# A change to a kernel

A Trainium2 kernel in raw Bass. Each change is traced through the code before it is run; then its result is given, and at the end why.

## The inputs

The reference program's inputs, by name, type and shape:

~~~text
x: float32 [2, 1024, 256]
ctx_1024: float32 [2, 77, 256]
fside_BxS2_0: float32 [2, 77]
g_xattn: float32 [1]
g_ffn: float32 [1]
L0_xattn_Wq: float32 [256, 1024]
L0_xattn_Wk: float32 [256, 1024]
L0_xattn_Wv: float32 [256, 1024]
L0_xattn_Wo: float32 [1024, 256]
L0_ffn_wr: float32 [256, 8]
L0_ffn_br: float32 [8]
L0_ffn_w1: float32 [8, 256, 1024]
L0_ffn_b1: float32 [8, 1024]
L0_ffn_w2: float32 [8, 1024, 256]
L0_ffn_b2: float32 [8, 256]
~~~

## The kernel

This version passes the check below. Parts that the changes do not touch are left out, as marked.

~~~python
import concourse.bass as bass
from concourse import mybir
from contextlib import ExitStack
F32 = mybir.dt.float32
F16 = mybir.dt.float16
BF16 = mybir.dt.bfloat16
I32 = mybir.dt.int32
U32 = mybir.dt.uint32
ALU = mybir.AluOpType
ACT = mybir.ActivationFunctionType
X_AXIS = mybir.AxisListType.X
P = 128
EPS = 1e-5
def gated_cross_attention_then_routed_ffn(nc, x, ctx_in, ind, g_attn, g_ffn, wq, wk, wv, wo,
                                          wr, br, w1, b1, w2, b2, out):
    B, NQ, D = x.shape
    KEYS = ctx_in.shape[1]
    HD = 64
    H = wq.shape[1] // HD
    NE, _, F = w1.shape
    DK = D // P
    FC = F // P
    PAIRS = H // 2
    HK = H * KEYS
    KC = -(-HK // P)
    HKP = KC * P
    T = B * NQ // P
    assert B == 2 and D == 256 and T == 16 and F == 1024 and NE == 8
    HPB = 512 // KEYS
    BANKS = [(h0, min(HPB, H - h0)) for h0 in range(0, H, HPB)]
    NB = len(BANKS)
    PPB = HPB // 2
    SC_A = 64.0
    SC_P = 1024.0
    SC_VW = 16.0
    SC_W1 = 64.0
    SC_W2 = 256.0
    NTOK = B * NQ
    CAP = NTOK + P
    NT = (NTOK + NE * (P - 1)) // P
    ROWS = 4
    RW = D + 4
    PAD_ID = 4095.0
    rowbuf = nc.dram_tensor("rowbuf", (NE * CAP + P, RW), F32, kind="Internal").ap()
    PK = 2 * KEYS
    spans = [[(a, c * P - a * PK) for a in range(PAIRS) if -P < c * P - a * PK < PK] for c in range(KC)]
    OFF = -min(o for chunk in spans for _, o in chunk)
    WID = OFF + P + max(o for chunk in spans for _, o in chunk)
    outf = out.rearrange("b n d -> (b n) d")
    FLAG = 5
    ctx = ExitStack()
    with ctx:
        def sb(name, shape, dt):
            return ctx.enter_context(nc.sbuf_tensor(name, shape, dt))
        def sem(name):
            return ctx.enter_context(nc.semaphore(name))
        WE = 2 * F
        WALL = sb("WALL", [P, NE, 4, WE], F16)
        wflat = WALL[:, :, :, :].rearrange("p e q n -> p (e q n)")
        EXP = 4 * WE
        def early(expert, n, off=0):
            a = expert * EXP + 2 * off
            return wflat[:, a:a + 2 * n].bitcast(F32)
        NBD = PAIRS * B * 2 * KEYS
# ... lines 65 to 71 left out
        wk_s = early(4, DK * H * HD).rearrange("p (k n) -> p k n", k=DK)
# ... lines 73 to 102 left out
        rstd1 = sb("rstd1", [P, T], F32)
        nhalf = sb("nhalf", [P, T], F32)
        bst1 = sb("bst1", [P, T, 6], F32)
        bst = sb("bst", [P, 6], F32)
# ... lines 107 to 125 left out
        jrow = sb("jrow", [P, NT, NE], F32)
        ecap = sb("ecap", [P, NE], F32)
        tA = sb("tA", [P, NT * NE], F32)
        tB = sb("tB", [P, NT * NE], F32)
        nt_e = sb("nt_e", [P, NE], F32)
        cum_e = sb("cum_e", [P, NE], F32)
        ej = sb("ej", [P, NT], F32)
        sj = sb("sj", [P, NT], F32)
        kj = sb("kj", [P, NT], F32)
        vj = sb("vj", [P, NT], F32)
        etab = sb("etab", [P, NT], I32)
        rtab = sb("rtab", [P, NT], I32)
        ptab = sb("ptab", [P, NE], I32)
        ppos = sb("ppos", [P, NE], I32)
        lane = sb("lane", [P, 1], F32)
        GROUP = 4
        DIGITS = GROUP + 2
        QP = -(-(NT + FLAG) // GROUP)
        assert NE ** DIGITS < 2 ** 24
        epad = sb("epad", [P, GROUP * QP + DIGITS], F32)
        qacc = sb("qacc", [P, 2, QP], F32)
        qtab = sb("qtab", [P, QP], I32)
        sc1 = ctx.enter_context(nc.sbuf_tensor("padrow", [P, RW], F32))
        inner = ExitStack()
        def sbi(name, shape, dt):
            return inner.enter_context(nc.sbuf_tensor(name, shape, dt))
        xth = sbi("xth", [P, DK, T * P], F16)
# ... lines 153 to 171 left out
        yb = sbi("yb", [P, D], F32)
        yt = sbi("yt", [P, D], F32)
        yo = sbi("yo", [P, 2, D], F32)
        inner.close()
        ps = [ctx.enter_context(nc.psum_tensor(f"ps{i}", [P, 512], F32)) for i in range(8)]
        S = ps[0:NB]
        PT = ps[3:6]
        O = ps[6]
        R = ps[7]
        RT, RS, RP = R[:, 0:D], R[:, D:D + NE], O[:, D:D + NE]
        CPB = 4
        PTB = [(c0, min(CPB, KC - c0)) for c0 in range(0, KC, CPB)]
        ld_ctx, ld_wk, ld_wv, ld_wq, ld_wo = (sem(n) for n in ("ld_ctx", "ld_wk", "ld_wv", "ld_wq", "ld_wo"))
        ld_x = [sem("ld_x0"), sem("ld_x1")]
        ld_small = sem("ld_small")
        ld_b1 = sem("ld_b1")
        consts = sem("consts")
        passed = sem("passed")
        const_id = sem("const_id")
        bd_zero = sem("bd_zero")
        filled = sem("filled")
        act_out = sem("act_out")
        dve_out = sem("dve_out")
        gate_ok = sem("gate_ok")
        vsc_ok = sem("vsc_ok")
# ... lines 197 to 237 left out
        s_ct = sem("s_ct")
        row_free = [sem(f"row_free{r}") for r in range(ROWS)]
        ld_xr = [sem("ld_xr0"), sem("ld_xr1")]
        w_in = [sem("w_in0"), sem("w_in1")]
        w_hi = sem("w_hi")
        w_lo = sem("w_lo")
        pad0 = sem("pad0")
        padded = sem("padded")
        pool_padded = sem("pool_padded")
        ld_b2 = sem("ld_b2")
        tab = sem("tab")
        tabs_ok = sem("tabs_ok")
        n_ok = sem("n_ok")
        ld_ra = [sem("ld_ra0"), sem("ld_ra1")]
        ld_rb = [sem("ld_rb0"), sem("ld_rb1")]
        f_xn = sem("f_xn")
        f_xt = sem("f_xt")
        f_xh = sem("f_xh")
        f_xl = sem("f_xl")
        f_h = sem("f_h")
        f_ge = sem("f_ge")
        f_hh = sem("f_hh")
        f_hl = sem("f_hl")
        f_y = sem("f_y")
        f_t1 = sem("f_t1")
# ... lines 263 to 267 left out
        NCONSTS = 13
        def wait(eng, s, v):
            if not isinstance(v, int) or v > 0:
                eng.wait_ge(s, v)
        def wait_apart(eng, s, v):
            wait(eng, s, v)
            eng.sem_inc(passed, 1)
        LAG = 4
        PEEL = 8
        def steps(eng, body):
            for s in range(PEEL):
                body(s, s % ROWS)
            with eng.Fori(PEEL // ROWS, T // ROWS) as q:
                for r in range(ROWS):
                    body(ROWS * q + r, r)
            for s in range(T, T + LAG):
                body(s, s % ROWS)
        VWF = KC // 2
        VW_STEPS = {0: range(0, 3), 1: range(3, VWF)}
        def vw_parts(s):
            return [(B - 1, i, i, ps[6 + i % 2]) for i in VW_STEPS.get(s, ())] if isinstance(s, int) else []
        def vw_at(i, b):
            return [v[:, b, 2 * i:2 * i + 2, :].rearrange("p c d -> p (c d)") for v in (vwh, vwl)]
        def has(s, lag):
            return not isinstance(s, int) or 0 <= s - lag < T
        FPEEL = 12
        def fsteps(eng, body):
            for s in range(FPEEL):
                body(s, s % GROUP)
            with eng.Fori(FPEEL // GROUP, NT // GROUP) as q:
                for r in range(GROUP):
                    body(GROUP * q + r, r)
            for s in range(NT - NT % GROUP, NT + FLAG):
                body(s, s % GROUP)
        PAD_SPLIT = (3, 6)
        FIRST = 4
        def fhas(s, lag):
            return not isinstance(s, int) or 0 <= s - lag < NT
        NP = 2 * NE
        AT_STEP = {1: 0, 2: 1, 3: 2, 4: 3, 16: 4, 17: 5, 18: 6, 19: 7}
        BETWEEN = range(len(AT_STEP), len(AT_STEP) + 0)
        AT_FSTEP = {p - BETWEEN.stop + 3: p for p in range(BETWEEN.stop, NP)}
        assert max(AT_FSTEP) < FPEEL
        def load_piece(p):
            if p >= 2:
                nc.sync.wait_ge(w_hi, p - 1)
                nc.sync.wait_ge(w_lo, p - 1)
            if p % 2 == 0:
                src, dst = w1[p // 2].rearrange("(k p) n -> p k n", p=P), stage[:, 0, :].rearrange(
                    "p (k n) -> p k n", k=DK)
            else:
                src, dst = w2[p // 2].rearrange("(c p) d -> p c d", p=P), stage[:, 1, :].rearrange(
                    "p (c d) -> p c d", c=FC)
            nc.sync.dma_start(dst, src).then_inc(w_in[p % 2], 16)
        def halves(p):
            place = WALL[:, p // 2, 2 * (p % 2):2 * (p % 2) + 2, :].rearrange("p q n -> p (q n)")
            if p % 2 == 0:
                return place[:, 0:WE], place[:, WE:2 * WE], stage[:, 0, :]
            place = place.rearrange("p (c q d) -> p c q d", q=2, d=D)
            return place[:, :, 0, :], place[:, :, 1, :], stage[:, 1, :].rearrange("p (c d) -> p c d", d=D)
        def high_of_piece(p):
            nc.scalar.wait_ge(w_in[p % 2], 16 * (p // 2 + 1))
            hi, _, src = halves(p)
            nc.scalar.activation(hi, src, ACT.Copy, scale=(SC_W1, SC_W2)[p % 2]).then_inc(w_hi, 1)
        def low_of_piece(p):
            nc.vector.wait_ge(w_hi, p + 1)
            hi, lo, src = halves(p)
            nc.vector.scalar_tensor_tensor(lo, src, (SC_W1, SC_W2)[p % 2], hi, ALU.mult, ALU.subtract)\
                .then_inc(w_lo, 1)
        fills = [("ctxT", 0, "D")]
        fills += [("k", g, "D") for g in range(NB)]
        fills += [("wqT", g, "AD"[g % 2]) for g in range(4)]
        fills += [("b1", 0, "D")]
        fills += [("a", (b, k, g), "D") for b in range(B) for k in range(DK) for g in range(NB)]
        fills += [("v", g, "D") for g in range(NB)]
        fills += [("x", g, "D") for g in range(T // 2)]
        fills += [("vw", (b, i), "D") for b in range(B - 1) for i in range(KC // 2)]
        released = []
        n_rel = {"A": 0, "D": 0}
        for kind, _, who in fills:
            n_rel[who] += 1
            released.append((who, n_rel[who]))
        hi_done = sem("hi_done")
        his = {}
        for n, (kind, _, _) in enumerate(fills):
            if kind in ("a", "x", "vw"):
                his[n] = len(his) + 1
        of_kind = {}
        for n, (kind, arg, _) in enumerate(fills):
            of_kind.setdefault(kind, []).append(n)
        LN1_AT = (of_kind["a"][5], of_kind["a"][11])
        def emptied(eng, n):
            who, v = released[n]
            eng.wait_ge(act_out if who == "A" else dve_out, v)
        def all_emptied(eng, kind):
            for who in "AD":
                v = max([released[n][1] for n in of_kind[kind] if released[n][0] == who], default=0)
                if v:
                    eng.wait_ge(act_out if who == "A" else dve_out, v)
        @block.sync
        def _(sp):
            sp.dma_start(ctx_s[:, :, :], ctx_in.rearrange("b k d -> k b d")).then_inc(ld_ctx, 16)
            sp.dma_start(wk_s, wk.rearrange("(k p) n -> p k n", p=P)).then_inc(ld_wk, 16)
            xv = x.rearrange("b (n p) d -> p n b d", p=P)
            xa = xall.rearrange("p (n b) d -> p n b d", b=B)
            sp.dma_start(wq_s, wq.rearrange("(k p) n -> p k n", p=P)).then_inc(ld_wq, 16)
            for i in range(2):
                for b in range(B):
                    sp.dma_start(xa[:, i * T // 4:(i + 1) * T // 4, b, :],
                                 xv[:, i * T // 4:(i + 1) * T // 4, b, :]).then_inc(ld_x[i], 16)
            sp.dma_start(wv_s, wv.rearrange("(k p) n -> p k n", p=P)).then_inc(ld_wv, 16)
            sp.dma_start(wo_s, wo.rearrange("(a p) d -> p a d", p=P)).then_inc(ld_wo, 16)
            sp.wait_ge(filled, len(fills))
            for p in range(BETWEEN.start):
                load_piece(p)
            sp.wait_ge(pad0, 1)
            sp.dma_start(rowbuf[NE * CAP:NE * CAP + P, :], sc1[:, :]).then_inc(padded, 16)
            sp.wait_ge(tabs_ok, 1)
            with sp.Fori(0, PAD_SPLIT[0]) as e:
                r = sp.value_load(ptab[0:1, bass.ds(e, 1)], min_val=0, max_val=NE * CAP)
                sp.dma_start(rowbuf[bass.ds(r, P), :], sc1[:, :]).then_inc(padded, 16)
            for p in BETWEEN:
                load_piece(p)
            sp.wait_ge(padded, 16 * (PAD_SPLIT[1] + 1))
            sp.wait_ge(pool_padded, 16 * (NE - PAD_SPLIT[1]))
            for i in range(ROWS):
                sp.wait_ge(row_free[i], 16 * (T // ROWS))
            def load_rows(t, buf, sems):
                r = sp.value_load(rtab[0:1, bass.ds(t, 1)], min_val=0, max_val=NE * CAP)
                sp.dma_start(buf, rowbuf[bass.ds(r, P), :]).then_inc(sems, 16)
            for t in range(FIRST):
                wait(sp, f_xn, t - 1)
                load_rows(t, ra[:, t % 2, :], ld_ra[t % 2])
            sp.wait_ge(s_pv, T)
            sp.dma_start(b2t[:, :, :].rearrange("p e d -> p (e d)"),
                         b2.rearrange("e d -> (e d)").unsqueeze(0).to_broadcast([P, NE * D])).then_inc(ld_b2, 16)
            for p in range(BETWEEN.stop, BETWEEN.stop + 2):
                load_piece(p)
            def fbody(s, quad):
                par = quad % 2
                if not isinstance(s, int) or FIRST <= s + 1 < NT:
                    wait(sp, f_xn, s)
                    load_rows(s + 1, ra[:, 1 - par, :], ld_ra[1 - par])
                if fhas(s, 4):
                    t = s - 4
                    wait(sp, f_yo, t - 1)
                    wait(sp, f_id, t - 1)
                    load_rows(t, rb[:, par, :], ld_rb[par])
                if isinstance(s, int) and s in AT_FSTEP and AT_FSTEP[s] + 2 < NP:
                    load_piece(AT_FSTEP[s] + 2)
            fsteps(sp, fbody)
        @block.gpsimd
        def _(pool):
# ... lines 421 to 431 left out
            pool.memset(seen[:, :], 0.0).then_inc(consts, 1)
            pool.memset(nhalf[:, :], -0.5).then_inc(consts, 1)
            pool.memset(epad[:, :], 0.0).then_inc(consts, 1)
            iota = lambda dst, pattern, base, cm: pool.iota(
# ... lines 436 to 439 left out
            iota(jrow[:, :, :], [[1, NT], [0, NE]], 0, 0)
            iota(ecap[:, :], [[CAP, NE]], 0, 0)
            iota(lane[:, :], [[0, 1]], 0, 1)
            for r in range(ROWS):
                pool.iota(row[:, r, D + 2:D + 3], [[0, 1]], base=(r % B) * NQ + (r // B - ROWS // B) * P,
# ... lines 445 to 452 left out
            pool.wait_ge(ln1_ve, 1)
            pool.tensor_tensor(rstd1[:, 0:T // 2], rstd1[:, 0:T // 2], nhalf[:, 0:T // 2], ALU.pow)\
                .then_inc(ln1_rs, 1)
            pool.wait_ge(ln1_ve, 2)
            pool.tensor_tensor(rstd1[:, T // 2:T], rstd1[:, T // 2:T], nhalf[:, T // 2:T], ALU.pow)\
                .then_inc(ln1_rs, 1)
            def body(s, quad):
                par = quad % 2
                if has(s, 3):
                    pool.wait_ge(s_ve, s - 3 + 1)
                    pool.tensor_tensor(row[:, (quad + 1) % ROWS, D:D + 1], ve2[:, :], nhalf[:, 0:1], ALU.pow).then_inc(s_rs, 1)
                if has(s, 0):
                    pool.wait_ge(s_rz, s + 1)
                    pv = probs[:, par, 0:HK].rearrange("p (h k) -> p h k", h=H)
                    pool.tensor_tensor(pv, pv, rz[:, par, :].unsqueeze(2).to_broadcast([P, H, KEYS]),
                                       ALU.mult).then_inc(s_nm, 1)
                if has(s, 4):
                    wait_apart(pool, s_po, s - 4 + 1)
                    pool.indirect_dma_start(rowbuf[:, :], bass.IndirectOffsetOnAxis(pos[:, quad, :], 0),
                                            row[:, quad, :], None).then_inc(row_free[quad], 16)
            steps(pool, body)
            pool.wait_ge(tabs_ok, 1)
            for e in range(PAD_SPLIT[1], NE):
                pool.indirect_dma_start(rowbuf[:, :], bass.IndirectOffsetOnAxis(ppos[:, e:e + 1], 0),
                                        sc1[:, :], None).then_inc(pool_padded, 16)
            def fbody(s, quad):
                par = quad % 2
                if fhas(s, 2):
                    t = s - 2
                    pool.wait_ge(f_hh, t + 1)
                    wait(pool, f_y, t - 1)
                    pool.tensor_tensor(hl[:, par, :, :], hid[:, par, :, :], hh[:, par, :, :],
                                       ALU.subtract).then_inc(f_hl, 1)
                if fhas(s, 5):
                    pool.wait_ge(f_id, s - 5 + 1)
                    pool.wait_ge(f_yo, s - 5 + 1)
                    pool.sem_inc(passed, 1)
                    pool.indirect_dma_start(outf[:, :], bass.IndirectOffsetOnAxis(ids[:, 1 - par, :], 0),
                                            yo[:, 1 - par, :], None, bounds_check=NTOK - 1,
                                            oob_is_err=False).then_inc(f_sc[1 - par], 16)
# ... lines 493 to 496 left out
        def _(act):
# ... lines 498 to 505 left out
            act.activation(gates[:, 2:4], gates[:, 0:2], ACT.Tanh).then_inc(gate_ok, 1)
            for n, (kind, arg, who) in enumerate(fills):
                bank = ps[n % 8]
                if kind == "k" or kind == "v":
                    pass
                elif kind == "wqT" and who == "A":
                    act.wait_ge(filled, n + 1)
                    act.activation(wqT[:, 2 * arg:2 * arg + 2, :].rearrange("p a d -> p (a d)"),
                                   bank[:, :], ACT.Copy).then_inc(act_out, 1)
                elif kind == "a":
                    b, k, g = arg
                    h0, nh = BANKS[g]
                    act.wait_ge(filled, n + 1)
                    act.activation(ah[:, b, k, h0 * KEYS:(h0 + nh) * KEYS], bank[:, 0:nh * KEYS],
                                   ACT.Copy, scale=SC_A / HD ** 0.5).then_inc(hi_done, 1)
                elif kind == "x":
                    act.wait_ge(filled, n + 1)
                    act.activation(xth[:, :, 2 * arg * P:(2 * arg + 2) * P],
                                   bank[:, :].rearrange("p (k m) -> p k m", k=DK), ACT.Copy).then_inc(hi_done, 1)
                elif kind == "vw":
                    b, i = arg
                    act.wait_ge(filled, n + 1)
                    act.activation(vwh[:, b, 2 * i:2 * i + 2, :].rearrange("p c d -> p (c d)"), bank[:, :],
                                   ACT.Copy).then_inc(hi_done, 1)
                for half, at in enumerate(LN1_AT):
                    if n == at:
                        act.wait_ge(ln1_nr, half + 1)
# ... lines 533 to 535 left out
            def body(s, quad):
                par = quad % 2
                if has(s, 0):
                    wait(act, s_pt, NB * (s - 1))
                    wait(act, s_rz, s - 1)
                    for g, (h0, nh) in enumerate(BANKS):
                        act.wait_ge(s_nb, NB * s + g + 1)
                        for h in range(h0, h0 + nh):
# ... lines 544 to 547 left out
                        ins.then_inc(s_ex, 1)
                        for b, i, n, bank in vw_parts(s)[g:(g + 1 if g < NB - 1 else VWF)]:
                            act.wait_ge(vw_full, n + 1)
                            act.activation(vw_at(i, b)[0], bank[:, :], ACT.Copy).then_inc(vw_hi, 1)
                if has(s, 2):
                    t = s - 2
                    wait(act, s_x2, t - 1)
                    bt = par
                    if isinstance(s, int):
                        src = x[bt, (t // 2) * P:(t // 2 + 1) * P, :]
                    else:
                        src = x[bt, bass.ds((t - bt) * (P // 2), P), :]
                    act.dma_start(xr[:, par, :], src).then_inc(ld_xr[par], 16)
                if has(s, 1):
                    t = s - 1
                    wait(act, s_pv, t - 1)
                    for g, (c0, n) in enumerate(PTB):
                        act.wait_ge(s_pt, NB * t + g + 1)
                        act.activation(pth[:, 1 - par, c0:c0 + n, :].rearrange("p c m -> p (c m)"),
                                       PT[g][:, 0:n * P], ACT.Copy, scale=SC_P).then_inc(s_ph, 1)
                if isinstance(s, int) and s in AT_STEP and s < T:
                    high_of_piece(AT_STEP[s])
                if has(s, 3):
                    act.wait_ge(s_t2, s - 3 + 1)
                    wait(act, s_ro, s - 3)
                    act.activation(xt2[:, :, :].rearrange("p k m -> p (k m)"), RT, ACT.Copy).then_inc(s_tc, 1)
                if isinstance(s, int) and s in AT_STEP and s >= T:
                    if s == T:
                        act.wait_ge(s_sc, NB * T)
                        act.wait_ge(s_pt, NB * T)
                    high_of_piece(AT_STEP[s])
            steps(act, body)
            act.wait_ge(pad0, 1)
            act.wait_ge(tabs_ok, 1)
            with act.Fori(*PAD_SPLIT) as e:
                r = act.value_load(ptab[0:1, bass.ds(e, 1)], min_val=0, max_val=NE * CAP)
                act.dma_start(rowbuf[bass.ds(r, P), :], sc1[:, :]).then_inc(padded, 16)
            for p in BETWEEN:
                high_of_piece(p)
            def fbody(s, quad):
                par = quad % 2
                if fhas(s, 1):
                    t = s - 1
                    act.wait_ge(f_xt, t + 1)
                    wait(act, f_h, 2 * (t - 1))
                    act.activation(fxh[:, 1 - par, :, :].rearrange("p k m -> p (k m)"), ps[1 - par][:, 0:D],
                                   ACT.Copy).then_inc(f_xh, 1)
                if fhas(s, 2):
                    t = s - 2
                    e = act.value_load(etab[0:1, bass.ds(t, 1)], min_val=0, max_val=NE - 1)
                    wait(act, f_hl, t - 1)
                    for g in range(2):
                        act.wait_ge(f_h, 2 * t + g + 1)
                        for c in range(FC // 2):
                            cc = g * FC // 2 + c
                            ins = act.activation(hid[:, par, cc, :], ps[2 + 2 * par + g][:, c * P:(c + 1) * P],
                                                 ACT.Gelu, bias=b1c[:, bass.ds(e * FC + cc, 1)],
                                                 scale=1.0 / SC_W1)
                        ins.then_inc(f_ge, 1)
                if isinstance(s, int) and s in AT_FSTEP:
                    high_of_piece(AT_FSTEP[s])
            fsteps(act, fbody)
        @block.tensor
        def _(pe):
            pe.wait_ge(consts, NCONSTS)
            for n, (kind, arg, who) in enumerate(fills):
                bank = ps[n % 8]
                if n >= 8:
                    emptied(pe, n - 8)
                if kind == "ctxT":
                    pe.wait_ge(ld_ctx, 16)
                    for k in range(DK):
                        for b in range(B):
                            c = (k * B + b) * KEYS
                            ins = pe.transpose(bank[:, c:c + KEYS], ctx_s[:, b, k * P:(k + 1) * P],
                                               ident[0:KEYS, 0:KEYS])
                elif kind in "kv":
                    if arg == 0:
                        emptied(pe, of_kind["ctxT"][0])
                        pe.wait_ge(ld_wk if kind == "k" else ld_wv, 16)
                    w = wk_s if kind == "k" else wv_s
                    pairs = range(arg * PPB, min((arg + 1) * PPB, PAIRS))
                    for i, a in enumerate(pairs):
                        for k in range(DK):
                            ins = pe.matmul(bank[:, i * B * KEYS:(i + 1) * B * KEYS],
                                            w[:, k, a * P:(a + 1) * P], ctxT[:, k, :],
                                            start=(k == 0), stop=(k == DK - 1))
                elif kind == "wqT":
                    if arg == 0:
                        pe.wait_ge(ld_wq, 16)
                    for i in range(2):
                        for k in range(DK):
                            a = 2 * arg + i
                            ins = pe.transpose(bank[:, (i * DK + k) * P:(i * DK + k + 1) * P],
                                               wq_s[:, k, a * P:(a + 1) * P], ident[:, :])
                elif kind == "b1":
                    pe.wait_ge(ld_b1, 16)
                    ins = pe.transpose(bank[:, 0:NE * FC], b1r[:, :], ident[0:NE * FC, 0:NE * FC])
                elif kind == "a":
                    b, k, g = arg
                    if n == of_kind["a"][0]:
                        all_emptied(pe, "wqT")
                        all_emptied(pe, "k")
                    for i, a in enumerate(range(g * PPB, min((g + 1) * PPB, PAIRS))):
                        ins = pe.matmul(bank[:, i * 2 * KEYS:(i + 1) * 2 * KEYS], wqT[:, a, k * P:(k + 1) * P],
                                        kbd[:, a, b, :, :].rearrange("p j k -> p (j k)"), start=True, stop=True)
                elif kind == "x":
                    pe.wait_ge(ln1_xn, 2 * arg + 2)
                    for k in range(DK):
                        for i in range(2):
                            ins = pe.transpose(bank[:, (k * 2 + i) * P:(k * 2 + i + 1) * P],
                                               xn[:, 2 * arg + i, k * P:(k + 1) * P], ident[:, :])
                elif kind == "vw":
                    b, a = arg
                    if n == of_kind["vw"][0]:
                        all_emptied(pe, "v")
                        pe.wait_ge(ld_wo, 16)
                    for j in range(2):
                        chunk = spans[2 * a + j]
                        for i, (pair, o) in enumerate(chunk):
                            ins = pe.matmul(bank[:, j * D:(j + 1) * D], vb[b][:, pair, OFF + o:OFF + o + P],
                                            wo_s[:, pair, :], start=(i == 0), stop=(i == len(chunk) - 1))
# ... lines 670 to 672 left out
            def router(s):
                if has(s, 4):
                    t = s - 4
                    pe.wait_ge(s_tc, t + 1)
                    for k in range(DK):
                        ins = pe.matmul(RS, xt2[:, k, :], wr_s[:, k, :], start=(k == 0), stop=(k == DK - 1))
                    ins.then_inc(s_ro, 1)
            def body(s, quad):
# ... lines 681 to 726 left out
                if has(s, 4):
                    t = s - 4
                    pe.wait_ge(s_oh, t + 1)
                    pe.matmul(RP, upper[:, :], onehot[:, :], start=True, stop=False)
                    pe.matmul(RP, ones[:, :], seen[:, :], start=False, stop=True).then_inc(s_px, 1)
                if has(s, 3):
                    t = s - 3
# ... lines 734 to 738 left out
            pe.wait_ge(s_ct, T)
            pe.matmul(RP, ones[:, :], seen[:, :], start=True, stop=True).then_inc(n_ok, 1)
            pe.wait_ge(tabs_ok, 1)
            packed = [None]
            def part_of(e, at, n):
                return wflat[:, at:at + (NE - 1) * EXP + n][:, bass.ds(e * EXP, n)]
            def fbody(s, quad):
                par = quad % 2
                if quad == 0:
                    group = s // GROUP
                    packed[0] = pe.value_load(qtab[0:1, bass.ds(group, 1)], min_val=0,
                                              max_val=NE ** DIGITS - 1)
                def e_of(digit):
                    return packed[0] // NE ** digit % NE
                if fhas(s, 1):
                    t = s - 1
                    pe.wait_ge(f_xn, t + 1)
                    wait(pe, f_xl, t - 1)
                    for k in range(DK):
                        ins = pe.transpose(ps[1 - par][:, k * P:(k + 1) * P], xnf[:, 1 - par, k * P:(k + 1) * P],
                                           ident[:, :])
                    ins.then_inc(f_xt, 1)
                if fhas(s, 4):
                    t = s - 4
                    e_out = e_of(quad)
                    if isinstance(s, int) and s < FPEEL:
                        pe.wait_ge(w_lo, 2 * e_out + 2)
                    pe.wait_ge(f_hl, t + 1)
                    wait(pe, f_yo, t - 1)
                if fhas(s, 2):
                    t = s - 2
                    e_in = e_of(2 + quad)
                    if isinstance(s, int) and s < FPEEL:
                        pe.wait_ge(w_lo, 2 * e_in + 1)
                    pe.wait_ge(f_xl, t + 1)
                    wait(pe, f_ge, 2 * (t - 1))
                for c in range(FC):
                    if fhas(s, 2):
                        hb = ps[2 + 2 * par + c // (FC // 2)]
                        dst = hb[:, (c % (FC // 2)) * P:(c % (FC // 2) + 1) * P]
                        for k in range(DK):
                            for i, (q, r) in enumerate(((0, fxh), (0, fxl), (1, fxh))):
                                ins = pe.matmul(dst, part_of(e_in, q * WE + k * F + c * P, P),
                                                r[:, par, k, :],
                                                start=(k == 0 and i == 0), stop=(k == DK - 1 and i == 2))
                        if c % (FC // 2) == FC // 2 - 1:
                            ins.then_inc(f_h, 1)
                    if fhas(s, 4):
                        at = 2 * WE + c * 2 * D
                        wide = (ps[6 + par][:, :], hh[:, par, c, :], 2 * D)
                        narrow = (ps[6 + par][:, 0:D], hl[:, par, c, :], D)
                        for i, (dst, l, n) in enumerate((wide, narrow) if c < FC - 1 else (narrow, wide)):
                            ins = pe.matmul(dst, l, part_of(e_out, at, n), start=(c == 0 and i == 0),
                                            stop=(c == FC - 1 and i == 1))
                        if c == FC - 1:
                            ins.then_inc(f_y, 1)
                if isinstance(s, int) and s == FPEEL - 1:
                    pe.wait_ge(w_lo, NP)
            fsteps(pe, fbody)
        @block.vector
        def _(dve):
# ... lines 800 to 853 left out
            def statistics(half):
                h = slice(half * T // 2, (half + 1) * T // 2)
                dve.wait_ge(ld_x[half], 32)
                for t in range(h.start, h.stop):
                    dve.bn_stats(bst1[:, t, :], xall[:, t, :]).then_inc(ln1_st, 1)
                for t in range(h.start, h.stop):
                    dve.wait_ge(ln1_st, t + 1)
                    dve.bn_aggr(mv[:, t, :], bst1[:, t, :]).then_inc(ln1_mv, 1)
                dve.wait_ge(ln1_mv, h.stop)
                dve.tensor_scalar(rstd1[:, h], mv[:, h, 1], EPS, None, ALU.add).then_inc(ln1_ve, 1)
            def shift(half):
                h = slice(half * T // 2, (half + 1) * T // 2)
                dve.wait_ge(ln1_rs, half + 1)
                dve.scalar_tensor_tensor(nmr1[:, h], mv[:, h, 0], -1.0, rstd1[:, h], ALU.mult, ALU.mult)\
                    .then_inc(ln1_nr, 1)
            statistics(0)
            dve.wait_ge(gate_ok, 1)
            dve.tensor_scalar(vsc[:, :, :].rearrange("p b k -> p (b k)"), ind_b[:, :], gates[:, 2:3], SC_VW,
                              ALU.mult, ALU.mult).then_inc(vsc_ok, 1)
            for i, n in enumerate(of_kind["a"]):
                if i == 2:
# ... lines 875 to 885 left out
            def body(s, quad):
                par = quad % 2
                t3, t4, other, r3 = s - 3, s - 4, 1 - par, (quad + 1) % ROWS
                def largest(g):
                    h0, nh = BANKS[g]
                    dve.wait_ge(s_sc, NB * s + g + 1)
                    dve.tensor_reduce(mx[:, h0:h0 + nh],
                                      S[g][:, 0:nh * KEYS].rearrange("p (h k) -> p h k", k=KEYS),
                                      X_AXIS, ALU.max).then_inc(s_mx, 1)
                def negated(g):
                    h0, nh = BANKS[g]
                    dve.wait_ge(s_mx, NB * s + g + 1)
                    dve.tensor_scalar(nb[:, h0:h0 + nh], mx[:, h0:h0 + nh], -1.0 / SC_A, None, ALU.mult)\
                        .then_inc(s_nb, 1)
# ... lines 900 to 906 left out
                if has(s, 3):
# ... lines 908 to 910 left out
                    dve.scalar_tensor_tensor(row[:, r3, 0:D], O[:, 0:D], 1.0 / (SC_P * SC_VW), xr[:, other, :],
                                             ALU.mult, ALU.add).then_inc(s_x2, 1)
                if has(s, 0):
                    largest(NB - 1)
                if has(s, 4):
                    dve.wait_ge(s_ro, t4 + 1)
                    dve.tensor_tensor(sc8[:, :], RS, br_b[:, :], ALU.add).then_inc(s_sb, 1)
                if has(s, 0):
                    negated(NB - 1)
# ... lines 920 to 925 left out
                if has(s, 3):
                    dve.tensor_scalar(row[:, r3, D + 2:D + 3], row[:, r3, D + 2:D + 3], float(ROWS // B * P), None,
                                      ALU.add).then_inc(ids_ok, 1)
                if has(s, 4):
                    dve.wait_ge(s_ix, t4 + 1)
# ... lines 931 to 940 left out
                    dve.bn_aggr(mv2[:, :], bst[:, :]).then_inc(s_ag, 1)
                if has(s, 3):
                    dve.wait_ge(s_ag, t3 + 1)
                    dve.tensor_scalar(ve2[:, :], mv2[:, 1:2], EPS, None, ALU.add).then_inc(s_ve, 1)
                if has(s, 3):
                    dve.wait_ge(s_rs, t3 + 1)
                    dve.scalar_tensor_tensor(row[:, r3, D + 1:D + 2], mv2[:, 0:1], -1.0, row[:, r3, D:D + 1],
                                             ALU.mult, ALU.mult).then_inc(s_nr, 1)
                    wait(dve, s_t2, t3)
                    dve.wait_ge(s_nr, t3 + 1)
                    dve.tensor_scalar(xn2[:, :], row[:, r3, 0:D], row[:, r3, D:D + 1], row[:, r3, D + 1:D + 2],
                                      ALU.mult, ALU.add).then_inc(s_xn, 1)
                if isinstance(s, int) and s - 1 in AT_STEP and s < T:
                    low_of_piece(AT_STEP[s - 1])
                for b, i, n, bank in vw_parts(s):
                    dve.wait_ge(vw_hi, n + 1)
                    hi, lo = vw_at(i, b)
                    dve.tensor_tensor(lo, bank[:, :], hi, ALU.subtract).then_inc(vw_lo, 1)
                if has(s, 0):
                    dve.wait_ge(s_ex, NB * (s + 1))
                    dve.reciprocal(rz[:, par, :], z[:, par, :]).then_inc(s_rz, 1)
                if has(s, 4):
                    dve.wait_ge(s_px, t4 + 1)
                    dve.tensor_tensor_reduce(junk8[:, :], onehot[:, :], RP, 1.0, 0.0, ALU.mult, ALU.add,
                                             rank[:, :]).then_inc(s_rk, 1)
                    dve.tensor_tensor(seen[:, :], seen[:, :], onehot[:, :], ALU.add).then_inc(s_ct, 1)
                    dve.wait_ge(s_rk, t4 + 1)
                    dve.scalar_tensor_tensor(pos[:, quad, :], idxf[:, :], float(CAP), rank[:, :],
                                             ALU.mult, ALU.add).then_inc(s_po, 1)
                if has(s, 1):
                    t = s - 1
                    for g, (c0, n) in enumerate(PTB):
                        dve.wait_ge(s_ph, NB * t + g + 1)
                        dve.scalar_tensor_tensor(ptl[:, other, c0:c0 + n, :].rearrange("p c m -> p (c m)"),
                                                 PT[g][:, 0:n * P], SC_P,
                                                 pth[:, other, c0:c0 + n, :].rearrange("p c m -> p (c m)"),
                                                 ALU.mult, ALU.subtract).then_inc(s_pl, 1)
                if isinstance(s, int) and s - 1 in AT_STEP and T < s < T + LAG - 1:
                    low_of_piece(AT_STEP[s - 1])
            steps(dve, body)
            tabn = [0]
            def link(ins):
                tabn[0] += 1
                ins.then_inc(tab, 1)
                dve.wait_ge(tab, tabn[0])
            dve.wait_ge(n_ok, 1)
            v = lambda t, a, b: t[:, 0:a * b].rearrange("p (a b) -> p a b", a=a)
            link(dve.tensor_tensor(v(tA, NE, T), RP.unsqueeze(2).to_broadcast([P, NE, T]), k128[:, :, :],
                                   ALU.is_gt))
            dve.tensor_tensor(ptab[:, :], RP, ecap[:, :], ALU.add)
            dve.scalar_tensor_tensor(ppos[:, :], RP, lane[:, 0:1], ecap[:, :], ALU.add, ALU.add)
            link(dve.tensor_reduce(nt_e[:, :], v(tA, NE, T), X_AXIS, ALU.add))
            link(dve.tensor_tensor(v(tA, NE, NE), nt_e[:, :].unsqueeze(1).to_broadcast([P, NE, NE]),
                                   incl[:, :, :], ALU.mult))
            link(dve.tensor_reduce(cum_e[:, :], v(tA, NE, NE), X_AXIS, ALU.add))
            link(dve.tensor_tensor(v(tA, NT, NE), cum_e[:, :].unsqueeze(1).to_broadcast([P, NT, NE]),
                                   jrow[:, :, :], ALU.is_le))
            dve.tensor_reduce(ej[:, :], v(tA, NT, NE), X_AXIS, ALU.add)
            link(dve.tensor_tensor(v(tB, NT, NE), v(tA, NT, NE),
                                   nt_e[:, :].unsqueeze(1).to_broadcast([P, NT, NE]), ALU.mult))
            link(dve.tensor_reduce(sj[:, :], v(tB, NT, NE), X_AXIS, ALU.add))
            dve.tensor_scalar(vj[:, :], ej[:, :], float(NE), float(P), ALU.is_lt, ALU.mult)
            dve.tensor_scalar(epad[:, 4:4 + NT], ej[:, :], float(NE - 1), None, ALU.min)
            link(dve.tensor_tensor(kj[:, :], jrow[:, :, 0], sj[:, :], ALU.subtract))
            link(dve.tensor_tensor(kj[:, :], kj[:, :], vj[:, :], ALU.mult))
            dve.tensor_scalar(etab[:, :], ej[:, :], float(NE - 1), None, ALU.min)
            digit = lambda d: epad[:, d:d + GROUP * QP].rearrange("p (q g) -> p q g", g=GROUP)[:, :, 0]
            acc = digit(DIGITS - 1)
            for d in range(DIGITS - 2, -1, -1):
                to = qacc[:, d % 2, :] if d else qtab[:, :]
                link(dve.scalar_tensor_tensor(to, acc, float(NE), digit(d), ALU.mult, ALU.add))
                acc = to
            link(dve.scalar_tensor_tensor(rtab[:, :], ej[:, :], float(CAP), kj[:, :], ALU.mult, ALU.add))
            dve.memset(junk8[:, 0:1], 0.0).then_inc(tabs_ok, 1)
            for p in (AT_STEP[T + LAG - 2], AT_STEP[T + LAG - 1], *BETWEEN):
                low_of_piece(p)
            def fbody(s, quad):
                par = quad % 2
                if fhas(s, 0):
                    wait(dve, f_xt, s - 1)
                    dve.wait_ge(ld_ra[par], (s - par) * 8 + 16)
                    dve.tensor_scalar(xnf[:, par, :], ra[:, par, 0:D], ra[:, par, D:D + 1], ra[:, par, D + 1:D + 2],
                                      ALU.mult, ALU.add).then_inc(f_xn, 1)
                if fhas(s, 5):
                    t, other = s - 5, 1 - par
                    e = dve.value_load(etab[0:1, bass.ds(t, 1)], min_val=0, max_val=NE - 1)
                    dve.wait_ge(f_y, t + 1)
                    if isinstance(s, int) and t == 0:
                        dve.wait_ge(ld_b2, 16)
                    wait(dve, f_yo, t)
                    dve.scalar_tensor_tensor(yb[:, :], ps[6 + other][:, D:2 * D], 1.0 / SC_W2,
                                             b2t[:, :, :].rearrange("p e d -> p (e d)")[:, bass.ds(e * D, D)],
                                             ALU.mult, ALU.add).then_inc(f_t1, 1)
                    dve.wait_ge(ld_rb[other], (t - other) * 8 + 16)
                    wait(dve, f_sc[other], (t - other) * 8)
                    dve.tensor_copy(ids[:, other, :], rb[:, other, D + 2:D + 3]).then_inc(f_id, 1)
                    dve.wait_ge(f_t1, t + 1)
                    dve.scalar_tensor_tensor(yt[:, :], ps[6 + other][:, 0:D], 1.0 / SC_W2, yb[:, :],
                                             ALU.mult, ALU.add).then_inc(f_t2, 1)
                    dve.wait_ge(f_t2, t + 1)
                    dve.scalar_tensor_tensor(yo[:, other, :], yt[:, :], gates[:, 3:4], rb[:, other, 0:D],
                                             ALU.mult, ALU.add).then_inc(f_yo, 1)
                if fhas(s, 1):
                    t = s - 1
                    dve.wait_ge(f_xh, t + 1)
                    dve.tensor_tensor(fxl[:, 1 - par, :, :].rearrange("p k m -> p (k m)"), ps[1 - par][:, 0:D],
                                      fxh[:, 1 - par, :, :].rearrange("p k m -> p (k m)"),
                                      ALU.subtract).then_inc(f_xl, 1)
                if fhas(s, 2):
                    t = s - 2
                    dve.wait_ge(f_ge, 2 * (t + 1))
                    wait(dve, f_y, t - 1)
                    dve.tensor_copy(hh[:, par, :, :], hid[:, par, :, :]).then_inc(f_hh, 1)
                if isinstance(s, int) and s in AT_FSTEP:
                    low_of_piece(AT_FSTEP[s])
            fsteps(dve, fbody)
_INS = ['x', 'ctx_1024', 'fside_BxS2_0', 'g_xattn', 'g_ffn', 'L0_xattn_Wq', 'L0_xattn_Wk', 'L0_xattn_Wv',
        'L0_xattn_Wo', 'L0_ffn_wr', 'L0_ffn_br', 'L0_ffn_w1', 'L0_ffn_b1', 'L0_ffn_w2', 'L0_ffn_b2']
_OUTS = [((2, 1024, 256), 'float32')]
def kernel(**inputs):
# ... lines 1061 to 1066 left out
    for name in _INS:
        a = _np.ascontiguousarray(inputs[name])
        arrays[f"in_{name}_dram"] = a
        args.append(nc.dram_tensor(f"in_{name}_dram", a.shape, _mybir.dt.from_np(a.dtype), kind="ExternalInput").ap())
    for i, (shape, dtype) in enumerate(_OUTS):
        dt = _mybir.dt.from_np(_np.dtype(dtype))
        args.append(nc.dram_tensor(f"out_{i}_dram", shape, dt, kind="ExternalOutput").ap())
# ... lines 1074 to 1078 left out
~~~

## The check

Each version is built for the chip and then run in the instruction-level simulator with its race detector on. The run must end, and the outputs must be finite and agree with the reference within bounds. A version can fail by a data race, a semaphore race, a deadlock, NaN or inf, wrong values, a read of memory that it has not written, or a refusal by the build. The simulator fills memory that was never written with NaN and refuses most reads of bytes that still belong to an earlier tile.

## Change 1, to the kernel above

~~~diff
--- before.py
+++ after.py
@@ -137,6 +137,7 @@
         rtab = sb("rtab", [P, NT], I32)
         ptab = sb("ptab", [P, NE], I32)
         ppos = sb("ppos", [P, NE], I32)
+        gelu_at = sb("gelu_at", [P, 1], F32)
         lane = sb("lane", [P, 1], F32)
         GROUP = 4
         DIGITS = GROUP + 2
@@ -181,7 +182,8 @@
         RT, RS, RP = R[:, 0:D], R[:, D:D + NE], O[:, D:D + NE]
         CPB = 4
         PTB = [(c0, min(CPB, KC - c0)) for c0 in range(0, KC, CPB)]
-        ld_ctx, ld_wk, ld_wv, ld_wq, ld_wo = (sem(n) for n in ("ld_ctx", "ld_wk", "ld_wv", "ld_wq", "ld_wo"))
+        ld_ctx, ld_wv, ld_wq, ld_wo = (sem(n) for n in ("ld_ctx", "ld_wv", "ld_wq", "ld_wo"))
+        ld_wk = [sem("ld_wk0"), sem("ld_wk1")]
         ld_x = [sem("ld_x0"), sem("ld_x1")]
         ld_small = sem("ld_small")
         ld_b1 = sem("ld_b1")
@@ -247,6 +249,7 @@
         ld_b2 = sem("ld_b2")
         tab = sem("tab")
         tabs_ok = sem("tabs_ok")
+        pads_ok = sem("pads_ok")
         n_ok = sem("n_ok")
         ld_ra = [sem("ld_ra0"), sem("ld_ra1")]
         ld_rb = [sem("ld_rb0"), sem("ld_rb1")]
@@ -304,7 +307,8 @@
         def fhas(s, lag):
             return not isinstance(s, int) or 0 <= s - lag < NT
         NP = 2 * NE
-        AT_STEP = {1: 0, 2: 1, 3: 2, 4: 3, 16: 4, 17: 5, 18: 6, 19: 7}
+        AT_STEP = {1: 0, 2: 1, 3: 2, 5: 3, 16: 4, 17: 5, 18: 6, 19: 7}
+        LOW_AT = {2: (0, 0, 1), 3: (1, 0, 1), 4: (2, 0, 2), 5: (2, 1, 2), 6: (3, 0, 2), 7: (3, 1, 2)}
         BETWEEN = range(len(AT_STEP), len(AT_STEP) + 0)
         AT_FSTEP = {p - BETWEEN.stop + 3: p for p in range(BETWEEN.stop, NP)}
         assert max(AT_FSTEP) < FPEEL
@@ -329,11 +333,14 @@
             nc.scalar.wait_ge(w_in[p % 2], 16 * (p // 2 + 1))
             hi, _, src = halves(p)
             nc.scalar.activation(hi, src, ACT.Copy, scale=(SC_W1, SC_W2)[p % 2]).then_inc(w_hi, 1)
-        def low_of_piece(p):
+        def low_of_piece(p, part=0, parts=1):
             nc.vector.wait_ge(w_hi, p + 1)
             hi, lo, src = halves(p)
-            nc.vector.scalar_tensor_tensor(lo, src, (SC_W1, SC_W2)[p % 2], hi, ALU.mult, ALU.subtract)\
-                .then_inc(w_lo, 1)
+            n = src.shape[1] // parts
+            hi, lo, src = (v[:, part * n:(part + 1) * n] for v in (hi, lo, src))
+            ins = nc.vector.scalar_tensor_tensor(lo, src, (SC_W1, SC_W2)[p % 2], hi, ALU.mult, ALU.subtract)
+            if part == parts - 1:
+                ins.then_inc(w_lo, 1)
         fills = [("ctxT", 0, "D")]
         fills += [("k", g, "D") for g in range(NB)]
         fills += [("wqT", g, "AD"[g % 2]) for g in range(4)]
@@ -367,7 +374,8 @@
         @block.sync
         def _(sp):
             sp.dma_start(ctx_s[:, :, :], ctx_in.rearrange("b k d -> k b d")).then_inc(ld_ctx, 16)
-            sp.dma_start(wk_s, wk.rearrange("(k p) n -> p k n", p=P)).then_inc(ld_wk, 16)
+            for i, g in enumerate((slice(0, PPB * P), slice(PPB * P, H * HD))):
+                sp.dma_start(wk_s[:, :, g], wk.rearrange("(k p) n -> p k n", p=P)[:, :, g]).then_inc(ld_wk[i], 16)
             xv = x.rearrange("b (n p) d -> p n b d", p=P)
             xa = xall.rearrange("p (n b) d -> p n b d", b=B)
             sp.dma_start(wq_s, wq.rearrange("(k p) n -> p k n", p=P)).then_inc(ld_wq, 16)
@@ -382,13 +390,14 @@
                 load_piece(p)
             sp.wait_ge(pad0, 1)
             sp.dma_start(rowbuf[NE * CAP:NE * CAP + P, :], sc1[:, :]).then_inc(padded, 16)
-            sp.wait_ge(tabs_ok, 1)
+            sp.wait_ge(pads_ok, 1)
             with sp.Fori(0, PAD_SPLIT[0]) as e:
                 r = sp.value_load(ptab[0:1, bass.ds(e, 1)], min_val=0, max_val=NE * CAP)
                 sp.dma_start(rowbuf[bass.ds(r, P), :], sc1[:, :]).then_inc(padded, 16)
             for p in BETWEEN:
                 load_piece(p)
             sp.wait_ge(padded, 16 * (PAD_SPLIT[1] + 1))
+            sp.wait_ge(tabs_ok, 1)
             sp.wait_ge(pool_padded, 16 * (NE - PAD_SPLIT[1]))
             for i in range(ROWS):
                 sp.wait_ge(row_free[i], 16 * (T // ROWS))
@@ -471,7 +480,7 @@
                     pool.indirect_dma_start(rowbuf[:, :], bass.IndirectOffsetOnAxis(pos[:, quad, :], 0),
                                             row[:, quad, :], None).then_inc(row_free[quad], 16)
             steps(pool, body)
-            pool.wait_ge(tabs_ok, 1)
+            pool.wait_ge(pads_ok, 2)
             for e in range(PAD_SPLIT[1], NE):
                 pool.indirect_dma_start(rowbuf[:, :], bass.IndirectOffsetOnAxis(ppos[:, e:e + 1], 0),
                                         sc1[:, :], None).then_inc(pool_padded, 16)
@@ -578,10 +587,12 @@
                     high_of_piece(AT_STEP[s])
             steps(act, body)
             act.wait_ge(pad0, 1)
-            act.wait_ge(tabs_ok, 1)
+            act.wait_ge(pads_ok, 1)
             with act.Fori(*PAD_SPLIT) as e:
                 r = act.value_load(ptab[0:1, bass.ds(e, 1)], min_val=0, max_val=NE * CAP)
                 act.dma_start(rowbuf[bass.ds(r, P), :], sc1[:, :]).then_inc(padded, 16)
+            act.activation(gelu_at[:, :], nhalf[:, 0:1], ACT.Gelu)
+            act.wait_ge(tabs_ok, 1)
             for p in BETWEEN:
                 high_of_piece(p)
             def fbody(s, quad):
@@ -624,7 +635,9 @@
                 elif kind in "kv":
                     if arg == 0:
                         emptied(pe, of_kind["ctxT"][0])
-                        pe.wait_ge(ld_wk if kind == "k" else ld_wv, 16)
+                        pe.wait_ge(ld_wk[0] if kind == "k" else ld_wv, 16)
+                    elif kind == "k":
+                        pe.wait_ge(ld_wk[1], 16)
                     w = wk_s if kind == "k" else wv_s
                     pairs = range(arg * PPB, min((arg + 1) * PPB, PAIRS))
                     for i, a in enumerate(pairs):
@@ -950,8 +963,8 @@
                     dve.wait_ge(s_nr, t3 + 1)
                     dve.tensor_scalar(xn2[:, :], row[:, r3, 0:D], row[:, r3, D:D + 1], row[:, r3, D + 1:D + 2],
                                       ALU.mult, ALU.add).then_inc(s_xn, 1)
-                if isinstance(s, int) and s - 1 in AT_STEP and s < T:
-                    low_of_piece(AT_STEP[s - 1])
+                if isinstance(s, int) and s in LOW_AT:
+                    low_of_piece(*LOW_AT[s])
                 for b, i, n, bank in vw_parts(s):
                     dve.wait_ge(vw_hi, n + 1)
                     hi, lo = vw_at(i, b)
@@ -985,10 +998,11 @@
                 dve.wait_ge(tab, tabn[0])
             dve.wait_ge(n_ok, 1)
             v = lambda t, a, b: t[:, 0:a * b].rearrange("p (a b) -> p a b", a=a)
+            dve.tensor_tensor(ptab[:, :], RP, ecap[:, :], ALU.add).then_inc(pads_ok, 1)
+            dve.scalar_tensor_tensor(ppos[:, :], RP, lane[:, 0:1], ecap[:, :], ALU.add, ALU.add)\
+                .then_inc(pads_ok, 1)
             link(dve.tensor_tensor(v(tA, NE, T), RP.unsqueeze(2).to_broadcast([P, NE, T]), k128[:, :, :],
                                    ALU.is_gt))
-            dve.tensor_tensor(ptab[:, :], RP, ecap[:, :], ALU.add)
-            dve.scalar_tensor_tensor(ppos[:, :], RP, lane[:, 0:1], ecap[:, :], ALU.add, ALU.add)
             link(dve.tensor_reduce(nt_e[:, :], v(tA, NE, T), X_AXIS, ALU.add))
             link(dve.tensor_tensor(v(tA, NE, NE), nt_e[:, :].unsqueeze(1).to_broadcast([P, NE, NE]),
                                    incl[:, :, :], ALU.mult))
~~~

### Trace

1. The hunks in order.
 - `gelu_at`: a new [P, 1] F32 SBUF tensor from `sb`, about 4 bytes a partition.
 - `ld_wk` becomes a list of two semaphores.
 - `pads_ok`: one new semaphore.
 - `AT_STEP`: piece 3 moves from step 4 to step 5. `LOW_AT` is a new table of low halves.
 - `low_of_piece` takes `part` and `parts`; only the last part increments `w_lo`.
 - The `wk` load becomes two column-sliced DMAs.
 - Sync waits `pads_ok` before its padding loop and `tabs_ok` after `padded`.
 - Pool waits `pads_ok` 2 in place of `tabs_ok`.
 - Scalar waits `pads_ok` 1, pads, runs a Gelu into `gelu_at`, then waits `tabs_ok`.
 - Tensor waits `ld_wk[0]` for the first `k` fill and `ld_wk[1]` for the later ones.
 - Vector's body uses `LOW_AT`.
 - `ptab` and `ppos` move ahead of the first `link` and each increment `pads_ok`.

2. `gelu_at`. The line is `act.activation(gelu_at[:, :], nhalf[:, 0:1], ACT.Gelu)`. Both operands are SBUF F32, [P, 1], legal for the Scalar engine, and the result is finite. Is the read of `nhalf` ordered after its writer? `pool.memset(nhalf[:, :], -0.5).then_inc(consts, 1)` writes it; Tensor starts with `pe.wait_ge(consts, NCONSTS)`, later increments `n_ok`; Vector waits `n_ok` and increments `pads_ok`; Scalar waited `pads_ok` just above. `NCONSTS` stays 13 and no constant was added. Nothing printed reads `gelu_at`, and it lives in the outer `ctx`, so its missing increment orders nothing that is needed.

3. The `wk` split. `PPB = HPB // 2`, and the wqT fills cover pairs 0 to 7, so the width is 1024 if `PAIRS` is 8. For a `KEYS` giving `HPB` 6, `PPB` is 3 and the slices are columns 0:384 and 384:1024. Fill g=0 reads `w[:, k, a * P:(a + 1) * P]` for a in 0..2, columns 0..383, in both k. That is exactly the first slice for any `PPB`, because the range and the slice both end at `PPB * P`. Fills g=1 and above start at `PPB * P` and wait `ld_wk[1]`. The two slices together cover `H * HD`.

4. Could the second DMA, still writing, race with fill 0? The byte sets are disjoint per k row. A detector that boxed strided patterns would see overlap, since k=0 columns 384.. and k=1 columns 384.. surround k=1 columns 0..383. The `xall` loads already interleave the same way: two b slices of one half are written by unordered DMAs into `xa[:, ..., b, :]`. Boxing would therefore already refuse the kernel above. Each DMA has its own semaphore reaching 16, so neither can satisfy the other's wait; the Trainium skill's DMA page states that only the full 16 means all data landed. The `v` path keeps `ld_wv`: its later fills fall to `elif kind == "k"`, which is false.

5. Shapes in `low_of_piece`. Even p: `hi`, `lo`, `src` are [P, 2048] (`WE` = 2 * 1024). With parts=2, n is 1024 and the slices are 0:1024 and 1024:2048. Odd p: the views are [P, 8, 256]; with parts=2, n is 4, so `v[:, 0:4]` and `v[:, 4:8]` leave the last axis whole. Is a missing trailing index accepted? Indexing is NumPy-like, and `tile[:]` on a two-dimensional tensor already omits one. The slice axis is the chunk axis in all three views, so they match. Default calls give n equal to the full extent.

6. Steps by hand. High halves run on Scalar at steps 1, 2, 3, 5 for pieces 0 to 3. Low halves run on Vector:
 - step 2 is piece 0 whole, `w_lo` 1;
 - step 3 is piece 1 whole, `w_lo` 2;
 - step 4 is piece 2 first half, waits `w_hi` 3, no increment;
 - step 5 is piece 2 second half, `w_lo` 3;
 - step 6 is piece 3 first half, waits `w_hi` 4;
 - step 7 is piece 3 second half, `w_lo` 4.
 `PEEL` is 8, so steps 0 to 7 are all Python ints and no entry is lost to the `Fori`.

7. Does any of that cycle? `load_piece(2)` needs `w_hi` 1 and `w_lo` 1: Vector step 2, which needs Scalar step 1. Scalar step 3 then waits `w_in[0]` 32. `load_piece(3)` needs 2 and 2: Vector step 3, Scalar step 2. Scalar step 5 waits `w_in[1]` 32. Every wait points to an earlier or equal step: Vector step 6 waits on Scalar step 5, whose own needs from Vector are step 5 or earlier. `load_piece(4)` needs `w_lo` 3 from step 5, `load_piece(5)` needs 4 from step 7; their high halves come at 16 and 17. No cycle.

8. The removed condition `s - 1 in AT_STEP and s < T` reached s = 2, 3, 4, 5 only, since 16 to 19 give s ≥ 17. All four pieces appear in `LOW_AT`. Pieces 4 and 5 stay with `T < s < T + LAG - 1` (17, 18), and 6 and 7 after `steps`. The total of `w_lo` stays 16, which `pe.wait_ge(w_lo, NP)` needs.

9. Is part 0's unsignalled access covered by part 1's increment? Both are on Vector, whose queue the Trainium skill's tensor-engine page calls strict FIFO. FIFO alone is not a visibility fence for a same-engine read, but here part 1 reads none of part 0's output: the `lo` halves are disjoint. The consumers are on other queues and wait for an increment by a later Vector instruction. The kernel above rests on the same cover: the unsignalled `ppos` write was read by Pool after the `tabs_ok` of a later memset. The suspicion closes.

10. The padding tables. `dve.wait_ge(n_ok, 1)` still precedes both reads of `RP`, and `ecap` and `lane` were written under the constants. `ptab` gives `pads_ok` 1 and `ppos` gives 2, both from Vector in order, so a wait for 1 means `ptab` and Pool's wait for 2 means `ppos`. Scalar and Sync read only `ptab`; Pool reads only `ppos`. Tensor still waits `tabs_ok` before it writes `ps[6]` again, after the `is_gt` read of `RP`.

11. Do the earlier padding writes lose an order against the row scatters? `tabs_ok` depended only on `n_ok` and the Vector chain, and `pads_ok` is incremented by Vector after the same body steps and the same `n_ok` wait, so no order against the scatters is lost. The rows are disjoint too: scatters use `e * CAP + rank` with rank below the count, padding starts at `count + e * CAP` and spans P, and `CAP = NTOK + P`. `sc1` is covered for Scalar and Sync by `pad0`. Pool's own order with the writer of `sc1` lies in partly left-out lines. If that writer is Vector before the tables or Pool itself, the order holds as before.

12. Who still needs `tabs_ok`? Sync reads `rtab` in `load_rows` after its moved wait; Scalar reads `etab` in `fbody` after its new wait; Tensor reads `qtab` after its unchanged wait. Pool's `fbody` reads no table: its first `hl` write waits `f_hh`, which Vector issues after the tables, and its output scatter waits `f_id` and `f_yo`. Buffers sharing space across phases therefore keep their order through Vector. Counts on `padded` remain 1 + 3 + 3, 112, equal to `16 * (PAD_SPLIT[1] + 1)`. `tab` still counts one per `link`, since the moved lines were not linked.

13. Weighing. No wait lost its producer, no count changed and every new operand is legal. The riskiest new access is Pool reading `ppos` without `tabs_ok`; `pool.wait_ge(pads_ok, 2)` closes it. The next is fill 0 beside the second `wk` DMA, closed by the column ranges. The remaining doubt is in left-out lines, such as another user of `ld_wk`. The forecast is that the version passes.

Verdict before the run: it passes the check (chance of passing: 91 in 100).

### Result

The version passed the check.

## Why change 1 passed

A near version failed with a semaphore race:

~~~text
SemaphoreRace: PE (I-3190) waits for semaphore $101 ld_wk >= 16, which can be met by SP (I-53) (incremented it to 16) and also by SP (I-54) (incremented it to 32): on hardware the wait may pass after either.
~~~

From that version to this one:

~~~diff
--- before.py
+++ after.py
@@ -183,5 +183,6 @@
         CPB = 4
         PTB = [(c0, min(CPB, KC - c0)) for c0 in range(0, KC, CPB)]
-        ld_ctx, ld_wk, ld_wv, ld_wq, ld_wo = (sem(n) for n in ("ld_ctx", "ld_wk", "ld_wv", "ld_wq", "ld_wo"))
+        ld_ctx, ld_wv, ld_wq, ld_wo = (sem(n) for n in ("ld_ctx", "ld_wv", "ld_wq", "ld_wo"))
+        ld_wk = [sem("ld_wk0"), sem("ld_wk1")]
         ld_x = [sem("ld_x0"), sem("ld_x1")]
         ld_small = sem("ld_small")
@@ -374,6 +375,6 @@
         def _(sp):
             sp.dma_start(ctx_s[:, :, :], ctx_in.rearrange("b k d -> k b d")).then_inc(ld_ctx, 16)
-            for g in (slice(0, PPB * P), slice(PPB * P, H * HD)):
-                sp.dma_start(wk_s[:, :, g], wk.rearrange("(k p) n -> p k n", p=P)[:, :, g]).then_inc(ld_wk, 16)
+            for i, g in enumerate((slice(0, PPB * P), slice(PPB * P, H * HD))):
+                sp.dma_start(wk_s[:, :, g], wk.rearrange("(k p) n -> p k n", p=P)[:, :, g]).then_inc(ld_wk[i], 16)
             xv = x.rearrange("b (n p) d -> p n b d", p=P)
             xa = xall.rearrange("p (n b) d -> p n b d", b=B)
@@ -635,7 +636,7 @@
                     if arg == 0:
                         emptied(pe, of_kind["ctxT"][0])
-                        pe.wait_ge(ld_wk if kind == "k" else ld_wv, 16)
+                        pe.wait_ge(ld_wk[0] if kind == "k" else ld_wv, 16)
                     elif kind == "k":
-                        pe.wait_ge(ld_wk, 32)
+                        pe.wait_ge(ld_wk[1], 16)
                     w = wk_s if kind == "k" else wv_s
                     pairs = range(arg * PPB, min((arg + 1) * PPB, PAIRS))
~~~

The riskiest place is the split of the `wk` load. Two DMAs now fill `wk_s`, and Tensor wants the first `k` fill to start when only the first slice is in. What keeps it right is one semaphore per DMA: `.then_inc(ld_wk[i], 16)`, with `pe.wait_ge(ld_wk[0] if kind == "k" else ld_wv, 16)` for fill 0 and `pe.wait_ge(ld_wk[1], 16)` for later fills. Fill 0 reads columns below `PPB * P`, exactly the first slice.

The near version put both DMAs on one `ld_wk`. Its message names the pair: the wait of PE (I-3190) for 16 can be met by SP (I-53), which took the semaphore to 16, or by SP (I-54), which took it to 32. The simulator's order shows 16 first, but nothing orders the two.

The deciding rule is in the message and also in the Trainium skill's DMA page: two DMAs in flight on one semaphore can fill each other's count, because engines finish independently, so each in-flight buffer that is waited for on its own needs its own semaphore. On a chip, fill 0 could then read `wk_s` columns that have not landed; that is not run.

The trace in hindsight. Step 4 decided it: "Each DMA has its own semaphore reaching 16, so neither can satisfy the other's wait" is what separates this version from the near one. Recounted: `w_lo` reaches 4 by step 7, and `padded` reaches 112, which is 16 * 7. The pass settles, for this checker, step 4's question about interleaved column slices and step 5's about omitted trailing indices. Step 3 guessed `HPB` 6, but its argument holds for any `PPB`; step 11 left the writer of `sc1` to lines left out.

To carry over. When one load is split into several DMAs so that a consumer can start on the first part, check that each part has its own semaphore, or that a later part's increment is ordered after the wait or after the increments the wait counts, and that each wait's slice covers what is read next.
